# A change to a kernel

A Trainium2 kernel in raw Bass. Each change is traced through the code before it is run; then its result is given, and at the end why.

## The inputs

From the reference program:

~~~python
kernel_name = 'mk_conv_attn_hybrid_d2_conv_nchw256_r2_5ba38e'
~~~

The reference program's inputs, by name, type and shape:

~~~text
x: float32 [2, 128, 32, 32]
L0_conv_wq: float32 [128, 128]
L0_conv_bq: float32 [128]
L0_conv_wk: float32 [128, 128]
L0_conv_bk: float32 [128]
L0_conv_wv: float32 [128, 128]
L0_conv_bv: float32 [128]
L0_conv_gamma: float32 [128]
L0_conv_beta: float32 [128]
L1_attn_Wqkv: float32 [128, 3072]
L1_attn_bqkv: float32 [3072]
L1_attn_W0: float32 [1024, 128]
L1_attn_b0: float32 [128]
L1_ffn_Wr: float32 [128, 8]
L1_ffn_br: float32 [8]
L1_ffn_W1: float32 [8, 128, 256]
L1_ffn_b1: float32 [8, 256]
L1_ffn_W2: float32 [8, 256, 128]
L1_ffn_b2: float32 [8, 128]
L1_ffn_gamma: float32 [128]
L1_ffn_beta: float32 [128]
~~~

## The kernel

This version passes the check below. Parts that the changes do not touch are left out, as marked.

~~~python
from contextlib import ExitStack
import concourse.bass as bass
from concourse import mybir
F32 = mybir.dt.float32
BF16 = mybir.dt.bfloat16
F32R = mybir.dt.float32r
U32 = mybir.dt.uint32
ALU = mybir.AluOpType
ACT = mybir.ActivationFunctionType
AX_X = mybir.AxisListType.X
P = 128
NEG = -1.0e30
BIG = 3.0e38
BAND_KEYS = 362
def build(nc, t):
    x_in, out = t["x"], t["out"]
    B, C, H, W = x_in.shape
    HW = H * W
    N = B * HW
    assert C == P and W == 32 and B == 2
    GN_SIZE = C // 32
    BAND = BAND_KEYS
    KEYS = 3 * P
    BLOCKS = HW // P
    RUN = 16
    LINES = HW // RUN
    SHEARED = HW + RUN * RUN
    BUFS = 4
    D = C
    HEADS = t["L1_attn_Wqkv"].shape[1] // (3 * D)
    GROUP_AT = [0]
    for r in range(3):
        GROUP_AT.append(GROUP_AT[-1] + (HW - r + 2) // 3)
    SCORE_SCALE = float(D) ** -0.5
    TILES = HW // P
    PER_IMAGE = TILES
    E = t["L1_ffn_Wr"].shape[1]
# ... lines 38 to 54 left out
    with ctx:
        def sb(name, shape, dt=F32):
            return ctx.enter_context(nc.sbuf_tensor(name, shape, dt))
        def sem(name):
            return ctx.enter_context(nc.semaphore(name))
        ps = ctx.enter_context(nc.psum_tensor("ps", [P, 8 * 512], F32))
        def bank(n, lo=0, hi=512, rows=P):
            return ps[0:rows, n * 512 + lo:n * 512 + hi]
        def slot(n, lo=0, hi=1024):
            return ps[:, n * 1024 + lo:n * 1024 + hi]
        ident = sb("ident", [P, P])
        ident_b = sb("ident_b", [P, P], BF16)
# ... lines 67 to 70 left out
        head_sel = sb("head_sel", [9 * HEADS, HEADS, P], BF16)
# ... lines 72 to 76 left out
        NROWS = NVEC + E * FC + E
        NCOLS = NROWS + 3 * HEADS
        cols = sb("cols", [P, NCOLS])
        VEC = {n: cols[:, i:i + 1] for i, n in enumerate(
            ["L0_conv_bq", "L0_conv_bk", "L0_conv_bv", "L0_conv_gamma", "L0_conv_beta",
             "L1_attn_b0", "L1_ffn_gamma", "L1_ffn_beta"])}
        b1_all = cols[:, NVEC:NVEC + E * FC].rearrange("p (e f) -> p e f", f=FC)
        b2_all = cols[:, NVEC + E * FC:NROWS]
        bqkv = cols[:, NROWS:NCOLS].rearrange("p (j h) -> p j h", j=3)
        wqkv = sb("wqkv", [P, HEADS, 3, D])
        bqkv_q = sb("bqkv_q", [P, 3, HEADS])
        w0 = sb("w0", [P, HEADS, D])
# ... lines 89 to 93 left out
        centred = xq
        with ExitStack() as conv_only:
            conv_k_hi, conv_k_lo = (
                conv_only.enter_context(nc.sbuf_tensor(n, [P, 2, HW], F32R)) for n in ("conv_k_hi", "conv_k_lo"))
        squares = sb("squares", [P, N])
        xn = sb("xn", [P, N])
        queries_full = xq[:, 0:HW]
        vtok = sb("vtok", [P, 2, BLOCKS, C])
        conv_e = sb("conv_e", [P, 2, SHEARED])
        conv_o = conv_e[:, :, :].rearrange("p b n -> p (b n)")[:, 0:N]
        x1 = sb("x1", [P, N])
        ROWS = N // P
        mean_window = sb("mean_window", [P, 2 * ROWS - 1])
        row_sel = sb("row_sel", [ROWS, ROWS, P])
        rstd = sb("rstd", [ROWS, 2, P])
        norm_eps = sb("norm_eps", [P, 1])
        st = sb("st", [P, 64])
        bn6 = sb("bn6", [P, 6, 6])
# ... lines 112 to 117 left out
        with ExitStack() as middle:
            kT_hi, kT_lo, qT_hi, qT_lo = (
                middle.enter_context(nc.sbuf_tensor(n, [P, 2, HW], F32R)) for n in ("kT_hi", "kT_lo", "qT_hi", "qT_lo"))
        with ExitStack() as values_phase:
            t1, _, xs = (values_phase.enter_context(nc.sbuf_tensor(n, shape, F32)) for n, shape in (
# ... lines 123 to 132 left out
        with ExitStack() as key_input:
            xk = key_input.enter_context(nc.sbuf_tensor("xk", [P, 2, HW], F32))
# ... lines 135 to 140 stand in the diff
        diag_junk = sb("diag_junk", [P, P])
        diag_all = sb("diag_all", [P, HEADS * 2 * TILES])
# ... lines 143 to 148 left out
        vb = sb("vb", [P, 3, HEADS])
        vb_rest = sb("vb_rest", [P, 3, HEADS])
        vb3 = sb("vb3", [P, 3, 3, 3, HEADS], BF16)
# ... lines 152 to 164 stand in the diff
        b2sum = sb("b2sum", [P, 2])
        rt = sb("rt", [P, 12, 2, E])
# ... lines 167 to 170 left out
        hid = conv_o[:, :].rearrange("p (n f c) -> p n f c", n=2, f=FC)
        tokens_out = xv[:, :, :].rearrange("p b n -> p (b n)")
# ... lines 173 to 180 stand in the diff
        gn_stats, gn_apart, gn_square, gn_var, gn_root, gn_rstd = (sem(n) for n in (
            "gn_stats", "gn_apart", "gn_square", "gn_var", "gn_root", "gn_rstd"))
        ws_ready = [sem(f"ws_ready{b}") for b in range(2)]
        cb_ps, cb_sb = (sem(n) for n in ("cb_ps", "cb_sb"))
        k_ps, k_sb, k_lo_sb, q_ps, q_sb, q_lo_sb, v_ps, v_sb = (sem(n) for n in (
            "k_ps", "k_sb", "k_lo_sb", "q_ps", "q_sb", "q_lo_sb", "v_ps", "v_sb"))
# ... lines 187 to 195 stand in the diff
            return {n: sem(f"ln{k}_{n}") for n in (
                "mean", "centred", "square", "var", "sqrt", "rstd", "spread", "out")}
        LN = [ln_sems(k) for k in range(3)]
        k_hi, k_split, q_hi, q_full, q_split = (sem(n) for n in ("k_hi", "k_split", "q_hi", "q_full", "q_split"))
        job_ps, exp_done, tile_maxed = (sem(n) for n in ("job_ps", "exp_done", "tile_maxed"))
        bq_ready = sem("bq_ready")
        a_exp, a_sum, a3_ready, aT_ps, aT_sb = (sem(n) for n in ("a_exp", "a_sum", "a3_ready", "aT_ps", "aT_sb"))
        xv_ready = sem("xv_ready")
        ab_ps, xs_sb, xs_used = (sem(n) for n in ("ab_ps", "xs_sb", "xs_used"))
        t1_ready, t1_beta = sem("t1_ready"), sem("t1_beta")
        mb_ready, lg_ps, r_in, r_exp = (sem(n) for n in ("mb_ready", "logits_ps", "r_in", "r_exp"))
        idx_ready, w1_ready, w2_ready = sem("idx_ready"), sem("w1_ready"), sem("w2_ready")
        h_ps, h_full, h_sb, h_lo, y_ps, u_ready = (sem(n) for n in (
# ... lines 209 to 215 stand in the diff
        CHUNKS = HW // 512
        def score_bank(n):
# ... lines 218 to 220 left out
        def conv_at(step, lag):
            return step - lag if 0 <= step - lag < CONV_TILES else None
# ... lines 223 to 232 left out
        def sheared(b, i):
            start = conv_e[:, b, i * P:i * P + P]
            return bass.AP(tensor=start.tensor, offset=start.offset,
                           ap=[list(start.ap[0]), [RUN, P // RUN], [RUN + 1, RUN]])
        THIRDS = ((0, 22, 0), (22, 43, 2), (43, 64, 1))
        UNITS = 2 * HEADS
        SLOTS = 4
        def unit(u):
            return u // HEADS, u % HEADS
        def unit_jobs(u):
            jobs = []
# ... lines 244 to 259 stand in the diff
            for b in range(2):
                sp.dma_start(xq[:, b * HW:(b + 1) * HW], t["x_queries"][:, b, :]).then_inc(xq_in[b], 16)
# ... lines 262 to 267 stand in the diff
            sp.dma_start(w1[:, :, :], t["L1_ffn_W1"].rearrange("e c f -> c e f")).then_inc(ffn_in, 16)
            sp.dma_start(w2[:, :, :, :],
                         t["L1_ffn_W2"].rearrange("e (g f) c -> f e g c", f=P)).then_inc(ffn_in, 16)
            sp.dma_start(wr[:, :], t["L1_ffn_Wr"]).then_inc(ffn_in, 16)
            sp.dma_start(br[:, :], t["L1_ffn_br"].rearrange("(a e) -> a e", a=1)).then_inc(ffn_in, 16)
            of = out.rearrange("b c h w -> c b (h w)")
            for n in range(4):
                sp.wait_ge(out_ready, n + 1)
                b, half = n // 2, n % 2
                sp.dma_start(of[:, b, half * 512:(half + 1) * 512],
                             conv_o[:, n * 512:(n + 1) * 512]).then_inc(out_sem, 16)
            sp.wait_ge(out_sem, 64)
        @block.gpsimd
        def _(pool):
            g = nc.gpsimd
            count = [0]
            def step(inst):
                inst.then_inc(pool_step, 1)
                count[0] += 1
                pool.wait_ge(pool_step, count[0])
# ... lines 288 to 308 left out
            for part in range(3):
                inst = g.affine_select(out=head_sel[:, :, :], in_=head_sel[:, :, :], compare_op=ALU.not_equal,
# ... lines 311 to 314 left out
                else:
                    inst.then_inc(consts, 1)
            g.memset(probs[:, :, BAND:KEYS], 0.0).then_inc(zeroed, 1)
            g.memset(conv_e[:, :, :], 0.0).then_inc(zeroed, 1)
            pool.wait_ge(conv_w_in, 16)
            pool.wait_ge(gn_rstd, 4)
            g.tensor_scalar(conv_ws[:, 1, 1:3, :], conv_wT[:, 1:3, :], st[:, 23:24], 1.0, ALU.mult, ALU.mult)\
                .then_inc(ws_ready[1], 1)
            g.tensor_scalar(conv_ws[:, 1, 0, :], conv_wT[:, 0, :], st[:, 23:24], -1.0, ALU.mult, ALU.mult)\
# ... lines 324 to 329 stand in the diff
                    g.tensor_copy(vb3[:, :, part, copy, :], src[:, :, :]).then_inc(vb3_ready, 1)
                pool.wait_ge(vb3_ready, 3 * part + 3)
                if rest is not None:
                    step(g.tensor_tensor(rest[:, :, :], src[:, :, :], vb3[:, :, part, 0, :], ALU.subtract))
            def queries_remainder(u):
                pool.wait_ge(q_full, 3 * u + 3)
                g.tensor_tensor(qT_lo[:, u % 2, :], queries_full, qT_hi[:, u % 2, :].bitcast(F32), ALU.subtract)\
                    .then_inc(q_split, 1)
# ... lines 338 to 344 stand in the diff
                            g.tensor_copy(xv[:, image, lo:hi], xn[:, tok:tok + hi - lo]).then_inc(xv_ready, 1)
            for c in range(4):
                pool.wait_ge(xn_hi_ready, c + 1)
                at = slice(c * 512, (c + 1) * 512)
                g.tensor_tensor(xn_lo[:, at], xn[:, at], xn_hi[:, at].bitcast(F32), ALU.subtract)\
# ... lines 350 to 362 left out
        def _(act):
# ... lines 364 to 368 left out
            def load_table(function):
                n = probes[0]
                probes[0] += 1
                a.activation(table_probe[:, n:n + 1], ones[:, 0:1], function)
# ... lines 373 to 406 left out
            for s in range(CONV_STEPS):
                n = conv_at(s, LAG_T)
                if n is not None:
                    act.wait_ge(ct_ps, n + 1)
                    a.copy(probsT[:, n % BUFS, :], bank(out_bank(n), 0, KEYS)).then_inc(ct_sb, 1)
                n = conv_at(s, 0)
                if n is not None:
                    act.wait_ge(cm_sb, n + 1)
                    a.activation(probs[:, n % BUFS, 0:BAND], probs[:, n % BUFS, 0:BAND], ACT.Exp,
                                 bias=negmax[:, n % BUFS:n % BUFS + 1], scale=-1.0,
                                 accum_out=psums[:, n % BUFS:n % BUFS + 1]).then_inc(ce_sb, 1)
                n = conv_at(s, LAG_V)
                if n is not None:
# ... lines 420 to 424 left out
                    a.activation(sheared(b, i), bank(out_bank(n), KEYS, 512).rearrange("p (j r) -> p j r", r=RUN),
                                 ACT.Identity, bias=conv_b[:, 2, b:b + 1]).then_inc(cx_sb, 1)
                if s in STEP_JOB:
# ... lines 428 to 453 stand in the diff
                             ACT.Square).then_inc(LN[k]["square"], 1)
            def root(k, n, var_bank):
# ... lines 456 to 468 stand in the diff
                act.wait_ge(job_ps, JOB_AT["keys", u, 0] + 1)
                for lo, hi, j, _ in groups(1, b):
                    a.activation(kT_hi[:, u % 2, lo:hi], slot(job_slot(("keys", u, 0)), lo, hi), ACT.Identity,
                                 bias=bqkv[:, j, h:h + 1]).then_inc(k_hi, 1)
            def evacuate_queries(u):
                b, h = unit(u)
# ... lines 475 to 480 stand in the diff
                                     bias=bqkv_q[:, j, h:h + 1], scale=SCORE_SCALE).then_inc(signal, 1)
            def exponential(u, n):
# ... lines 483 to 486 left out
                a.activation(exps[:, n % 2, :], slot(job_slot(("score", u, n))), ACT.Exp,
                             bias=nmax_all[:, col:col + 1], accum_out=sum_all[:, col:col + 1]).then_inc(exp_done, 1)
            def weights_exponential(b):
                act.wait_ge(a_sum, b + 1)
                at = slice(b * HEADS * TILES, (b + 1) * HEADS * TILES)
                a.activation(a_all[:, at], a_rest[:, at], ACT.Exp).then_inc(a_exp, 1)
            def take_turned(b, n):
                if b:
                    act.wait_ge(aT_ps, 1)
                else:
                    act.wait_ge(job_ps, JOB_AT["turned", 0, 0] + 1)
# ... lines 498 to 503 stand in the diff
                        evacuate_keys(u + 1)
                    if n == 1 and u + 1 < UNITS:
                        evacuate_queries(u + 1)
# ... lines 507 to 513 stand in the diff
            load_table(ACT.Sqrt)
            def add_beta(b):
                act.wait_ge(t1_ready, 3 * b + 3)
                at = slice(b * HW, (b + 1) * HW)
                a.activation(x1[:, at], t1[:, at], ACT.Identity, bias=VEC["L1_ffn_beta"]).then_inc(t1_beta, 1)
            def round_tokens(c):
                act.wait_ge(LN[1]["out"], c + 1)
# ... lines 521 to 531 stand in the diff
            add_beta(1)
            round_tokens(2)
            round_tokens(3)
            for n, (src, e_at, col) in enumerate((
# ... lines 536 to 567 left out
        def _(pe):
# ... lines 569 to 602 left out
            def taken(kind, c):
                pe.wait_ge({"k": k_lo_sb, "q": q_lo_sb, "v": v_sb}[kind], c + 1)
# ... lines 605 to 627 left out
            for s in range(CONV_STEPS):
# ... lines 629 to 649 left out
                if n is not None:
# ... lines 651 to 662 left out
                    last.then_inc(ct_ps, 1)
                n = conv_at(s, LAG_V)
                if n is not None:
# ... lines 666 to 668 left out
                    for k in range(3):
                        last = mm(bank(out_bank(n), KEYS, 512), vtok[:, b, (i + k) % BLOCKS, :],
                                  probsT[:, n % BUFS, k * P:(k + 1) * P], start=(k == 0), stop=(k == 2))
                    last.then_inc(co_ps, 1)
                step_job(s)
                if s == 0:
# ... lines 675 to 700 stand in the diff
            def variances(k, part, n, c):
                chunks = LN_PARTS[k][part]
                pe.wait_ge(LN[k]["square"], c + 1)
                for i in range(4 * c, 4 * c + 4):
                    last = mm(bank(n, 0, P, rows=ROWS), mean_window[:, ROWS - 1 - i:2 * ROWS - 1 - i],
                              squares[:, i * P:(i + 1) * P], start=i == 4 * chunks[0],
                              stop=i == 4 * chunks[-1] + 3)
                if c == chunks[-1]:
                    last.then_inc(LN[k]["var"], 1)
            def spread(k, c, n):
                part = [c in chunks for chunks in LN_PARTS[k]].index(True)
                pe.wait_ge(LN[k]["rstd"], part + 1)
                for i in range(4 * c, 4 * c + 4):
                    last = mm(bank(n, i % 4 * P, (i % 4 + 1) * P), row_sel[:, i, :], rstd[:, part, :],
# ... lines 715 to 742 stand in the diff
                kind, u, n = JOBS[g - SLOTS]
                if kind == "score":
                    pe.wait_ge(exp_done, u * TILES + n + 1)
                elif kind == "keys":
# ... lines 747 to 752 stand in the diff
                b, h = unit(u)
                section = 1 if kind == "keys" else 0
                slot_free(JOB_AT[kind, u, 0])
                for at, n, j, tok in segments(section, b):
                    last = mm(slot(job_slot((kind, u, 0)), at, at + n), wqkv[:, h, j, :], xn[:, tok:tok + n],
                              start=True, stop=True)
                last.then_inc(job_ps, 1)
            def scores(u, tile):
# ... lines 761 to 766 left out
                for half in range(2):
                    at = slice(half * 512, (half + 1) * 512)
# ... lines 769 to 771 left out
                    last = mm(tgt, keys_lo, qT_hi[:, u % 2, at], start=False, stop=True)
                last.then_inc(job_ps, 1)
            def turn(b, n, signal):
                pe.wait_ge(a3_ready, 3 * b + 3)
                tgt = bank(n, rows=9 * HEADS).bitcast(BF16)
                for i in range(TILES):
                    last = nc.tensor.transpose(tgt[:, i * P:(i + 1) * P],
# ... lines 779 to 791 stand in the diff
                else:
                    project(kind, u)
            def value_biases(b):
                opened = set()
                for at, n, j, _ in segments(2, b):
                    first = at // 512 not in opened
                    opened.add(at // 512)
                    mm(slot(SUMS_SLOT[b], at, at + n), vbT[:, j, :], aT[:, b, at:at + n], start=first, stop=False,
                       skip_group_check=True)
            def broadcast(u):
                b, h = unit(u)
# ... lines 803 to 809 stand in the diff
                b, h = unit(u)
                pe.wait_ge(xs_sb, u + 1)
                for at, n, j, _ in segments(2, b):
                    last = mm(slot(SUMS_SLOT[b], at, at + n), fold[:, h, j, :], xs[:, u % 2, at:at + n],
                              start=False, stop=False, skip_group_check=True)
                last.then_inc(xs_used, 1)
# ... lines 816 to 822 left out
            for u in range(UNITS):
# ... lines 824 to 830 left out
                if u == 3:
                    pe.wait_ge(exp_done, UNITS * TILES)
# ... lines 833 to 853 stand in the diff
                b = c // 2
                mm(bank(2, b * E, (b + 1) * E), mbb[:, c, :], wr[:, :], start=c % 2 == 0, stop=False)
                if c % 2:
                    last = mm(bank(2, b * E, (b + 1) * E), ones[0:1, :], br[:, :], start=False, stop=True)
            last.then_inc(lg_ps, 1)
            def hidden(n):
                b, half, k = n // 4, n // 2 % 2, n % 2
# ... lines 861 to 864 left out
                at = slice((n // 2) * 512, (n // 2 + 1) * 512)
                for f in range(FC):
# ... lines 867 to 870 left out
                    mm(tgt, w1_lo[:, b, k, of], xn_hi[:, at], start=False, stop=True).then_inc(h_ps, 1)
# ... lines 872 to 910 left out
        def _(dve):
            v = nc.vector
            count = [0]
            def step(inst):
                inst.then_inc(dve_step, 1)
                count[0] += 1
                dve.wait_ge(dve_step, count[0])
# ... lines 918 to 1019 left out
            channel_stats(1, 768, 896, 15)
            channel_stats(1, 896, HW, 16)
# ... lines 1022 to 1045 stand in the diff
                                ALU.subtract).then_inc(LN[k]["centred"], 1)
            def reciprocals(k, n):
                dve.wait_ge(LN[k]["sqrt"], n + 1)
                v.reciprocal(rstd[:, n, :], rstd[:, n, :]).then_inc(LN[k]["rstd"], 1)
            def normalise(k, c, spread_bank, out_to, sums=None):
                dve.wait_ge(LN[k]["spread"], c + 1)
                at = slice(c * 512, (c + 1) * 512)
                if sums is None:
                    inst = v.tensor_tensor(out_to[:, at], centred[:, at], bank(spread_bank), ALU.mult)
                else:
                    inst = v.tensor_tensor_reduce(out=out_to[:, at], in0=bank(spread_bank), in1=centred[:, at],
# ... lines 1057 to 1069 stand in the diff
                for lo, hi, j, _ in groups(1, b):
                    inst = v.scalar_tensor_tensor(kT_lo[:, u % 2, lo:hi], slot(job_slot(("keys", u, 0)), lo, hi),
                                                  bqkv[:, j, h:h + 1], kT_hi[:, u % 2, lo:hi].bitcast(F32),
                                                  ALU.add, ALU.subtract)
                inst.then_inc(k_split, 1)
            def maximum(u, tile):
                col = u * TILES + tile
                place = job_slot(("score", u, tile))
                dve.wait_ge(job_ps, JOB_AT["score", u, tile] + 1)
# ... lines 1079 to 1103 left out
            def weights_next(b, n, whole, rest):
                dve.wait_ge(a3_ready, 3 * b + n)
                step(v.tensor_tensor(by_tile(rest, b), by_tile(whole, b),
                                     a3[:, b * TILES:(b + 1) * TILES, 0, n - 1, :], ALU.subtract))
                weights_part(b, n, rest)
            keys_remainder(0)
            for u in range(UNITS):
                for n in range(TILES):
# ... lines 1112 to 1117 stand in the diff
                        weights_first(0)
                    if (u, n) == (HEADS, 6):
                        weights_next(0, 1, a_all, a_rest)
                    if (u, n) == (HEADS, 7):
                        weights_next(0, 2, a_rest, a_all)
            dve.wait_ge(xv_ready, 6)
            def scale_tokens(u):
                b, h = unit(u)
# ... lines 1126 to 1132 stand in the diff
                lo, hi = GROUP_AT[r], GROUP_AT[r + 1]
                v.scalar_tensor_tensor(t1[:, b * HW + r:(b + 1) * HW:3], slot(SUMS_SLOT[b], lo, hi),
                                       VEC["L1_attn_b0"], x1[:, b * HW + r:(b + 1) * HW:3], ALU.add, ALU.add)\
                    .then_inc(t1_ready, 1)
            for u in range(UNITS):
# ... lines 1138 to 1144 left out
                    weights_next(1, 2, a_rest, a_all)
                if 9 <= u <= 11:
# ... lines 1147 to 1161 stand in the diff
                    .then_inc(mb_ready, 1)
# ... lines 1163 to 1170 stand in the diff
                v.tensor_reduce(rs_[:, col, :], src, AX_X, ALU.max, negate=True).then_inc(r_in, 1)
            def softmax_output(n, e_at, out_at, col):
                dve.wait_ge(r_exp, n)
                step(v.reciprocal(rs_[:, col + 1, :], rs_[:, col, :]))
                for b in range(2):
                    v.tensor_scalar(rt[:, out_at, b, :], rt[:, e_at, b, :], rs_[:, col + 1, b:b + 1], None,
                                    ALU.mult).then_inc(dve_step, 1)
# ... lines 1178 to 1262 left out
def kernel(**inputs):
# ... lines 1264 to 1274 left out
    _, _, h, w = inputs["x"].shape
    hw = h * w
    place = np.arange(hw)
    of_query = (48 * (place // 16) + 49 * (place % 16)) % hw
    turned = np.empty(hw, dtype=np.int64)
# ... lines 1280 to 1290 left out
    heads = inputs["L1_attn_Wqkv"].shape[1] // (3 * 128)
    vectors = [inputs[n][None] for n in ("L0_conv_bq", "L0_conv_bk", "L0_conv_bv", "L0_conv_gamma", "L0_conv_beta",
                                         "L1_attn_b0", "L1_ffn_gamma", "L1_ffn_beta")]
# ... lines 1294 to 1299 stand in the diff
        "x_keys": inputs["x"].reshape(2, 128, hw)[:, :, of_key].transpose(1, 0, 2),
        "conv_wT": np.stack([inputs[f"L0_conv_{n}"].T for n in ("wq", "wk", "wv")], axis=1),
        "band": np.where(np.stack(pieces, axis=1), 0.0, -NEG).astype(ml_dtypes.bfloat16),
    }
    for name, a in layouts.items():
        arrays[f"laid_{name}"] = np.ascontiguousarray(a)
        tensors[name] = nc.dram_tensor(f"laid_{name}", a.shape, mybir.dt.from_np(a.dtype), kind="ExternalInput").ap()
# ... lines 1307 to 1309 left out
~~~

## The check

Each version is built for the chip and then run in the instruction-level simulator with its race detector on. The run must end, and the outputs must be finite and agree with the reference within bounds. A version can fail by a data race, a semaphore race, a deadlock, NaN or inf, wrong values, a read of memory that it has not written, or a refusal by the build. The simulator fills memory that was never written with NaN and refuses most reads of bytes that still belong to an earlier tile. The race detector takes semaphore waits and drains, with what follows from them, as order. Queue order serves between TensorE's matmuls and transposes, except in the row-tile case below; on another engine it does not order a compute instruction's write after an earlier compute instruction's read, whatever the distance. It also counts as data races, when nothing orders them, two engines on one PSUM bank and 32-partition quadrant, reads included; two matmuls from different row tiles of one tiling mode into one bank and quadrant; and two Pool instructions in which different Q7 cores both read or both write the same 16 partitions, the cores being counted from each operand's start partition. A wait on an engine's compute instruction covers its earlier compute instructions. Most reads of SBUF or PSUM bytes last written under another tensor's name are refused, padding included.

## Change 1, to the kernel above

~~~diff
--- before.py
+++ after.py
@@ -135,6 +135,7 @@
         fold = sb("fold", [P, HEADS, 3, D])
         with ExitStack() as conv_mask:
             band = conv_mask.enter_context(nc.sbuf_tensor("band_sb", [P, PER_IMAGE, BAND], BF16))
+            wvT = conv_mask.enter_context(nc.sbuf_tensor("wvT", [P, HEADS, 3, C], F32))
         xn_hi = sb("xn_hi", [P, N], F32R)
         xn_lo = sb("xn_lo", [P, N], F32R)
         exps = sb("exps", [P, 2, HW], BF16)
@@ -152,13 +153,8 @@
         vbT = sb("vbT", [9 * HEADS, 3, P], BF16)
         xv = sb("xv", [P, 2, HW])
         FOLD_BANKS = 3 * HEADS // 4
-        FOLD_AT = (5, 7, 6, 5, 7, 6)
-        def wvT(n):
-            place = xv[:, :, :].rearrange("p b n -> p (b n)") if n < 4 else \
-                vtok[:, :, :, :].rearrange("p b n c -> p (b n c)")[:, 0:N]
-            return place[:, n % 4 * 512:(n % 4 + 1) * 512]
-        def wvT_block(n):
-            return wvT(n // 4)[:, n % 4 * D:(n % 4 + 1) * D]
+        FOLD_AT = (6, 7, 1, 2, 6, 7)
+        VB_BANK = 0
         fold_flat = fold[:, :, :, :].rearrange("p h j d -> p (h j d)")
         mb = sb("mb", [P, 4])
         mbb = sb("mbb", [P, 4, P])
@@ -173,8 +169,8 @@
         xq_in, xk_in = ([sem(f"{n}_landed{b}") for b in range(2)] for n in ("xq", "xk"))
         x_in_sem = sem("x_landed")
         mask_in = sem("mask_landed")
-        conv_w_in, cols_in, wqkv_in, w0_in, ffn_in = (sem(n) for n in (
-            "conv_w_landed", "cols_landed", "wqkv_landed", "w0_landed", "ffn_landed"))
+        conv_w_in, cols_in, wqkv_in, wvT_in, w0_in, ffn_in = (sem(n) for n in (
+            "conv_w_landed", "cols_landed", "wqkv_landed", "wvT_landed", "w0_landed", "ffn_landed"))
         out_sem = sem("out_stored")
         consts, ident_made = sem("consts"), sem("ident_made")
         pool_step, dve_step = sem("pool_step"), sem("dve_step")
@@ -187,9 +183,9 @@
         zeroed, folded = sem("zeroed"), sem("folded")
         cs_ps, cg_sb, cm_sb, ce_sb, cr_sb, cn_sb, ct_ps, ct_sb, co_ps, cx_sb = (
             sem(n) for n in ("cs_ps", "cg_sb", "cm_sb", "ce_sb", "cr_sb", "cn_sb", "ct_ps", "ct_sb", "co_ps", "cx_sb"))
-        bn_eps, bn_root = (sem(n) for n in ("bn_eps", "bn_root"))
-        bn_aff, bn_relu, x1_ready = sem("bn_aff"), sem("bn_relu"), sem("x1_ready")
-        f_T_ps, f_T_sb, f_m_ps, f_m_sb = (sem(n) for n in ("fold_T_ps", "fold_T_sb", "fold_m_ps", "fold_m_sb"))
+        bn_stats, bn_root = (sem(n) for n in ("bn_stats", "bn_root"))
+        bn_aff, bn_relu, bn_scaled, x1_ready = (sem(n) for n in ("bn_aff", "bn_relu", "bn_scaled", "x1_ready"))
+        f_m_ps, f_m_sb = (sem(n) for n in ("fold_m_ps", "fold_m_sb"))
         vb3_ready, norm_consts = sem("vb3_ready"), sem("norm_consts")
         vb_ps, vb_sb, vbT_ps, vbT_sb = (sem(n) for n in ("vb_ps", "vb_sb", "vbT_ps", "vbT_sb"))
         def ln_sems(k):
@@ -209,7 +205,7 @@
             "h_ps", "h_full", "h_sb", "h_lo", "y_ps", "u_ready"))
         xn_hi_ready, xn_lo_ready = sem("xn_hi_ready"), sem("xn_lo_ready")
         out_ready = sem("out_ready")
-        LN_PARTS = [((0, 1, 2, 3),), ((0, 1), (2, 3)), ((0, 1, 2), (3,))]
+        LN_PARTS = [((0, 1), (2, 3)), ((0, 1), (2, 3)), ((0, 1, 2), (3,))]
         CONV_TILES = N // P
         LAG_T, LAG_V = 2, 3
         CONV_STEPS = CONV_TILES + LAG_V
@@ -244,16 +240,17 @@
             for n in range(TILES):
                 if n == 1 and u + 1 < UNITS:
                     jobs += [("keys", u + 1, 0), ("queries", u + 1, 0)]
-                if (u, n) == TURN_AT:
-                    jobs.append(("turned", 0, 0))
+                for kind, at in EXTRA_AT.items():
+                    if at == (u, n):
+                        jobs.append((kind, 0, 0))
                 jobs.append(("score", u, n))
             return jobs
-        TURN_AT = (HEADS + 1, 4)
+        EXTRA_AT = {"spread": (0, 4), "biases": (1, 4), "turned": (HEADS + 1, 4)}
         JOBS = [("queries", 0, 0), ("keys", 0, 0)] + [job for u in range(UNITS) for job in unit_jobs(u)]
         JOB_AT = {job: g for g, job in enumerate(JOBS)}
         def job_slot(job):
             return JOB_AT[job] % SLOTS
-        SUMS_SLOT = (1, 0)
+        SUMS_SLOT = (3, 2)
         block = ctx.enter_context(nc.Block())
         @block.sync
         def _(sp):
@@ -262,6 +259,7 @@
                 sp.dma_start(xk[:, b, :], t["x_keys"][:, b, :]).then_inc(xk_in[b], 16)
             sp.wait_ge(xq_in[1], 16)
             sp.dma_start(wqkv[:, :, :, :], t["qkv_weights"]).then_inc(wqkv_in, 16)
+            sp.dma_start(wvT[:, :, :, :], t["qkv_weights_T"]).then_inc(wvT_in, 16)
             sp.dma_start(w0[:, :, :], t["L1_attn_W0"].rearrange("(d h) c -> d h c", h=HEADS)).then_inc(w0_in, 16)
             sp.dma_start(x[:, :].rearrange("p (b n) -> p b n", b=2), x_in.rearrange("b c h w -> c b (h w)"))\
                 .then_inc(x_in_sem, 16)
@@ -324,6 +322,11 @@
                 .then_inc(ws_ready[1], 1)
             pool.wait_ge(cols_in, 16)
             g.tensor_scalar(bqkv_q[:, :, :], bqkv[:, :, :], SCORE_SCALE, None, ALU.mult).then_inc(bq_ready, 1)
+            pool.wait_ge(bn_aff, 1)
+            pool.wait_ge(folded, 2)
+            for lo, hi, _ in THIRDS:
+                third = conv_e[:, 1, lo * RUN:hi * RUN]
+                g.tensor_scalar(third, third, st[:, 30:31], st[:, 31:32], ALU.mult, ALU.add).then_inc(bn_scaled, 1)
             pool.wait_ge(vb_sb, 1)
             for part, (src, rest) in enumerate(((vb, vb_rest), (vb_rest, vb), (vb, None))):
                 for copy in range(3):
@@ -338,7 +341,6 @@
             for u in range(UNITS):
                 queries_remainder(u)
                 if u == 1:
-                    pool.wait_ge(f_m_ps, FOLD_BANKS)
                     pool.wait_ge(LN[0]["out"], 4)
                     for image in range(2):
                         for lo, hi, _, tok in groups(2, image):
@@ -428,26 +430,22 @@
                     if STEP_JOB[s] == ("k", CHUNKS):
                         act.wait_ge(cb_sb, 6)
                     take_job(*STEP_JOB[s])
-            load_table(ACT.Sqrt)
-            def take_transposed(first, end):
-                for n in range(first, end):
-                    act.wait_ge(f_T_ps, n + 1)
-                    a.copy(wvT(n), bank(n)).then_inc(f_T_sb, 1)
-            def take_folded(first, end):
-                for n in range(first, end):
-                    act.wait_ge(f_m_ps, n + 1)
-                    a.copy(fold_flat[:, n * 512:(n + 1) * 512], bank(FOLD_AT[n])).then_inc(f_m_sb, 1)
-            take_transposed(0, 2)
-            act.wait_ge(bn_eps, 1)
-            a.activation(st[:, 26:27], st[:, 26:27], ACT.Sqrt).then_inc(bn_root, 1)
-            take_transposed(2, 4)
+                if s == CONV_TILES:
+                    load_table(ACT.Sqrt)
+            def take_folded(n):
+                act.wait_ge(f_m_ps, n + 1)
+                a.copy(fold_flat[:, n * 512:(n + 1) * 512], bank(FOLD_AT[n])).then_inc(f_m_sb, 1)
+            take_folded(0)
+            take_folded(1)
+            act.wait_ge(bn_stats, 1)
+            a.activation(st[:, 26:27], st[:, 25:26], ACT.Sqrt, bias=norm_eps[:, :]).then_inc(bn_root, 1)
             act.wait_ge(bn_aff, 1)
             act.wait_ge(folded, 2)
-            for b in range(2):
-                for lo, hi, _ in THIRDS:
-                    a.activation(conv_e[:, b, lo * RUN:hi * RUN], conv_e[:, b, lo * RUN:hi * RUN], ACT.Relu,
-                                 scale=st[:, 30:31], bias=st[:, 31:32]).then_inc(bn_relu, 1)
-            take_transposed(4, FOLD_BANKS)
+            for lo, hi, _ in THIRDS:
+                third = conv_e[:, 0, lo * RUN:hi * RUN]
+                a.activation(third, third, ACT.Relu, scale=st[:, 30:31], bias=st[:, 31:32]).then_inc(bn_relu, 1)
+            take_folded(2)
+            take_folded(3)
             def square(k, c):
                 act.wait_ge(LN[k]["centred"], c + 1)
                 a.activation(squares[:, c * 512:(c + 1) * 512], centred[:, c * 512:(c + 1) * 512],
@@ -456,13 +454,14 @@
                 act.wait_ge(LN[k]["var"], n + 1)
                 a.activation(rstd[:, n, :], bank(var_bank, 0, P, rows=ROWS), ACT.Sqrt, bias=norm_eps[0:ROWS, :])\
                     .then_inc(LN[k]["sqrt"], 1)
-            for c in range(4):
-                square(0, c)
-            take_folded(0, 2)
             act.wait_ge(norm_consts, 3)
-            root(0, 0, 4)
+            square(0, 0)
+            square(0, 1)
+            root(0, 0, 7)
+            square(0, 2)
+            square(0, 3)
+            root(0, 1, 0)
             load_table(ACT.Exp)
-            take_folded(2, FOLD_BANKS)
             act.wait_ge(bq_ready, 1)
             def evacuate_keys(u):
                 b, h = unit(u)
@@ -475,6 +474,8 @@
                 act.wait_ge(job_ps, JOB_AT["queries", u, 0] + 1)
                 if u:
                     act.wait_ge(q_split, u)
+                else:
+                    act.wait_ge(LN[0]["out"], 2)
                 for dst, signal in ((qT_hi[:, u % 2, :], q_hi), (queries_full, q_full)):
                     for lo, hi, j, _ in groups(0, b):
                         a.activation(dst[:, lo:hi], slot(job_slot(("queries", u, 0)), lo, hi), ACT.Identity,
@@ -498,6 +499,8 @@
                 a.copy(aT[:, b, :], bank(n, rows=9 * HEADS).bitcast(BF16)[:, 0:HW]).then_inc(aT_sb, 1)
             evacuate_queries(0)
             evacuate_keys(0)
+            take_folded(4)
+            take_folded(5)
             for u in range(UNITS):
                 for n in range(TILES):
                     if n == 0 and u + 1 < UNITS:
@@ -507,7 +510,7 @@
                     exponential(u, n)
                     if (u, n) == (HEADS, 4):
                         weights_exponential(0)
-                    if (u, n) == TURN_AT:
+                    if (u, n) == EXTRA_AT["turned"]:
                         take_turned(0, 2 * job_slot(("turned", 0, 0)))
             weights_exponential(1)
             take_turned(1, 2 * SUMS_SLOT[1])
@@ -521,11 +524,11 @@
                 a.copy(xn_hi[:, c * 512:(c + 1) * 512], xn[:, c * 512:(c + 1) * 512]).then_inc(xn_hi_ready, 1)
             square(1, 0)
             square(1, 1)
-            root(1, 0, 2)
+            root(1, 0, 6)
             add_beta(0)
             square(1, 2)
             square(1, 3)
-            root(1, 1, 4)
+            root(1, 1, 0)
             load_table(ACT.Exp)
             round_tokens(0)
             round_tokens(1)
@@ -675,26 +678,24 @@
                     pe.wait_ge(ws_ready[1], 2)
                     for j in (1, 0, 2):
                         mean_shift(1, j)
-            pe.wait_ge(wqkv_in, 16)
-            pe.wait_ge(cx_sb, N // P)
-            for n in range(3 * HEADS):
-                last = nc.tensor.transpose(bank(n // 4, n % 4 * D, (n % 4 + 1) * D), wqkv[:, n // 3, n % 3, :],
-                                           ident[:, :])
-                if n % 4 == 3:
-                    last.then_inc(f_T_ps, 1)
             pe.wait_ge(w0_in, 16)
+            pe.wait_ge(cols_in, 16)
+            pe.wait_ge(cm_sb, CONV_TILES)
             for h in range(HEADS):
-                last = mm(bank(6, 3 * h, 3 * h + 3), w0[:, h, :], bqkv[:, :, h], start=True, stop=True)
+                last = mm(bank(VB_BANK, 3 * h, 3 * h + 3), w0[:, h, :], bqkv[:, :, h], start=True, stop=True)
             last.then_inc(vb_ps, 1)
             def fold_products(n):
-                if n == 2:
-                    pe.wait_ge(vb_sb, 1)
-                elif n > 2:
-                    pe.wait_ge(f_m_sb, n - 2)
+                if n >= 4:
+                    pe.wait_ge(f_m_sb, n - 3)
                 for m in range(4 * n, 4 * n + 4):
-                    last = mm(bank(FOLD_AT[n], m % 4 * D, (m % 4 + 1) * D), wvT_block(m), w0[:, m // 3, :],
+                    last = mm(bank(FOLD_AT[n], m % 4 * D, (m % 4 + 1) * D), wvT[:, m // 3, m % 3, :], w0[:, m // 3, :],
                               start=True, stop=True)
                 last.then_inc(f_m_ps, 1)
+            pe.wait_ge(wvT_in, 16)
+            for job in (("q", 2 * CHUNKS - 1), ("v", 2 * CHUNKS - 1)):
+                taken(*job)
+            for n in range(4):
+                fold_products(n)
             def channel_means(k, c, source, name, n):
                 mm(bank(n), mean_w[:, :], source[:, c * 512:(c + 1) * 512], start=True, stop=True)\
                     .then_inc(LN[k][name], 1)
@@ -715,28 +716,24 @@
                               start=True, stop=True)
                 last.then_inc(LN[k]["spread"], 1)
             pe.wait_ge(norm_consts, 3)
-            for c in range(4):
-                pe.wait_ge(x1_ready, 3 * (c // 2 + 1))
-                pe.wait_ge(f_T_sb, c + 1)
-                channel_means(0, c, x1, "mean", c)
-            pe.wait_ge(f_T_sb, FOLD_BANKS)
-            fold_products(0)
-            fold_products(1)
-            for c in range(4):
-                variances(0, 0, 4, c)
-            fold_products(2)
-            fold_products(3)
-            pe.wait_ge(LN[0]["centred"], 4)
-            for c in range(4):
-                spread(0, c, c)
-            fold_products(4)
-            fold_products(5)
-            pe.wait_ge(vb3_ready, 9)
-            for j in range(3):
-                last = nc.tensor.transpose(bank(4, rows=9 * HEADS).bitcast(BF16)[:, j * P:(j + 1) * P],
-                                           vb3[:, j, :, :, :].rearrange("p q a h -> p (q a h)"), ident_b[:, :])
-            last.then_inc(vbT_ps, 1)
-            pe.wait_ge(LN[0]["out"], 4)
+            pe.wait_ge(cx_sb, CONV_TILES)
+            pe.wait_ge(x1_ready, 3)
+            channel_means(0, 0, x1, "mean", 3)
+            channel_means(0, 1, x1, "mean", 4)
+            pe.wait_ge(x1_ready, 6)
+            channel_means(0, 2, x1, "mean", 5)
+            pe.wait_ge(f_m_sb, 1)
+            channel_means(0, 3, x1, "mean", 6)
+            pe.wait_ge(f_m_sb, 2)
+            variances(0, 0, 7, 0)
+            variances(0, 0, 7, 1)
+            pe.wait_ge(vb_sb, 1)
+            variances(0, 1, 0, 2)
+            variances(0, 1, 0, 3)
+            pe.wait_ge(LN[0]["centred"], 2)
+            spread(0, 0, 3)
+            spread(0, 1, 4)
+            pe.wait_ge(LN[0]["sqrt"], 2)
             def slot_free(g):
                 if g < SLOTS:
                     return
@@ -747,6 +744,10 @@
                     pe.wait_ge(k_split, u + 1)
                 elif kind == "queries":
                     pe.wait_ge(q_full, 3 * u + 3)
+                elif kind == "spread":
+                    pe.wait_ge(LN[0]["out"], 4)
+                elif kind == "biases":
+                    pe.wait_ge(vbT_sb, 1)
                 else:
                     pe.wait_ge(aT_sb, 1)
             def project(kind, u):
@@ -779,13 +780,41 @@
                                                a3[:, b * TILES + i, :, :, :].rearrange("p q a h -> p (q a h)"),
                                                ident_b[:, :])
                 last.then_inc(signal, 1)
+            def spread_rest(n):
+                pe.wait_ge(LN[0]["rstd"], 2)
+                for i in range(8, 16):
+                    last = mm(bank(n + i // 4 - 2, i % 4 * P, (i % 4 + 1) * P), row_sel[:, i, :], rstd[:, 1, :],
+                              start=True, stop=True)
+                last.then_inc(job_ps, 1)
+            def turn_biases(n):
+                pe.wait_ge(vb3_ready, 9)
+                for j in range(3):
+                    last = nc.tensor.transpose(bank(n, rows=9 * HEADS).bitcast(BF16)[:, j * P:(j + 1) * P],
+                                               vb3[:, j, :, :, :].rearrange("p q a h -> p (q a h)"), ident_b[:, :])
+                last.then_inc(job_ps, 1)
+            pe.wait_ge(wqkv_in, 16)
+            pe.wait_ge(LN[0]["out"], 1)
+            pe.wait_ge(f_m_sb, 3)
             project("queries", 0)
+            pe.wait_ge(LN[0]["out"], 2)
+            pe.wait_ge(f_m_sb, 4)
             project("keys", 0)
-            pe.wait_ge(f_m_sb, FOLD_BANKS)
-            pe.wait_ge(vbT_sb, 1)
-            for kind, u, n in JOBS[2:]:
+            pe.wait_ge(LN[0]["centred"], 4)
+            fold_products(4)
+            fold_products(5)
+            for g, (kind, u, n) in enumerate(JOBS):
+                if g < 2:
+                    continue
+                if g == SLOTS - 1:
+                    pe.wait_ge(f_m_sb, FOLD_BANKS)
                 if kind == "score":
                     scores(u, n)
+                elif kind == "spread":
+                    slot_free(g)
+                    spread_rest(2 * (g % SLOTS))
+                elif kind == "biases":
+                    slot_free(g)
+                    turn_biases(2 * (g % SLOTS))
                 elif kind == "turned":
                     slot_free(JOB_AT[kind, u, n])
                     turn(0, 2 * job_slot((kind, u, n)), job_ps)
@@ -803,7 +832,7 @@
                 if u >= 2:
                     pe.wait_ge(xs_sb, u - 1)
                 for half in range(2):
-                    last = mm(slot(2 + u % 2, half * 512, (half + 1) * 512), head_sel[:, h, :],
+                    last = mm(slot(u % 2, half * 512, (half + 1) * 512), head_sel[:, h, :],
                               aT[:, b, half * 512:(half + 1) * 512], start=True, stop=True)
                 last.then_inc(ab_ps, 1)
             def value_products(u):
@@ -833,21 +862,21 @@
                     turn(1, 2 * SUMS_SLOT[1], aT_ps)
                 if u == 11:
                     pe.wait_ge(t1_ready, 3)
-                    channel_means(1, 0, t1, "mean", 2)
-                    channel_means(1, 1, t1, "mean", 3)
+                    channel_means(1, 0, t1, "mean", 6)
+                    channel_means(1, 1, t1, "mean", 7)
                 if u == 14:
                     pe.wait_ge(LN[1]["centred"], 2)
-                    variances(1, 0, 2, 0)
-                    variances(1, 0, 2, 1)
-            spread(1, 0, 2)
-            spread(1, 1, 3)
+                    variances(1, 0, 6, 0)
+                    variances(1, 0, 6, 1)
+            spread(1, 0, 6)
+            spread(1, 1, 7)
             pe.wait_ge(t1_ready, 6)
-            channel_means(1, 2, t1, "mean", 0)
-            channel_means(1, 3, t1, "mean", 1)
-            variances(1, 1, 4, 2)
-            variances(1, 1, 4, 3)
-            spread(1, 2, 5)
-            spread(1, 3, 6)
+            channel_means(1, 2, t1, "mean", 4)
+            channel_means(1, 3, t1, "mean", 5)
+            variances(1, 1, 0, 2)
+            variances(1, 1, 0, 3)
+            spread(1, 2, 1)
+            spread(1, 3, 3)
             pe.wait_ge(ffn_in, 64)
             for c in range(4):
                 pe.wait_ge(mb_ready, c + 1)
@@ -1022,24 +1051,29 @@
             fold_sheared(1)
             channel_stats(1, 0, 256, 16)
             dve.wait_ge(dve_step, count[0])
-            step(v.bn_aggr(st[:, 24:26], bn6[:, :, :]))
-            v.tensor_scalar(st[:, 26:27], st[:, 25:26], 1e-5, None, ALU.add).then_inc(bn_eps, 1)
+            v.bn_aggr(st[:, 24:26], bn6[:, :, :]).then_inc(bn_stats, 1)
+            dve.wait_ge(bn_stats, 1)
+            step(v.tensor_scalar(st[:, 27:28], st[:, 24:25], -1.0, None, ALU.mult))
             dve.wait_ge(bn_root, 1)
-            step(v.reciprocal(st[:, 26:27], st[:, 26:27]))
-            step(v.tensor_tensor(st[:, 30:31], st[:, 26:27], VEC["L0_conv_gamma"], ALU.mult))
-            step(v.tensor_tensor(st[:, 27:28], st[:, 24:25], st[:, 30:31], ALU.mult))
-            v.tensor_tensor(st[:, 31:32], VEC["L0_conv_beta"], st[:, 27:28], ALU.subtract).then_inc(bn_aff, 1)
+            step(v.reciprocal(st[:, 28:29], st[:, 26:27]))
+            step(v.tensor_tensor(st[:, 30:31], st[:, 28:29], VEC["L0_conv_gamma"], ALU.mult))
+            v.scalar_tensor_tensor(st[:, 31:32], st[:, 30:31], st[:, 27:28], VEC["L0_conv_beta"], ALU.mult, ALU.add)\
+                .then_inc(bn_aff, 1)
             dve.wait_ge(vb_ps, 1)
-            v.tensor_copy(vb[:, :, :], bank(6, 0, 3 * HEADS).rearrange("p (h j) -> p j h", j=3)).then_inc(vb_sb, 1)
+            v.tensor_copy(vb[:, :, :], bank(VB_BANK, 0, 3 * HEADS).rearrange("p (h j) -> p j h", j=3)).then_inc(vb_sb, 1)
             dve.wait_ge(x_in_sem, 16)
             for b in range(2):
                 for n, (lo, hi, first) in enumerate(THIRDS):
                     x_at, x1_at = (whole[:, b * HW:(b + 1) * HW].rearrange("p (j r) -> p j r", r=RUN)[:, first::3, :]
                                    for whole in (x, x1))
-                    dve.wait_ge(bn_relu, 3 * b + n + 1)
-                    v.tensor_tensor(x1_at, x_at,
-                                    conv_e[:, b, lo * RUN:hi * RUN].rearrange("p (j r) -> p j r", r=RUN),
-                                    ALU.add).then_inc(x1_ready, 1)
+                    third = conv_e[:, b, lo * RUN:hi * RUN].rearrange("p (j r) -> p j r", r=RUN)
+                    if b == 0:
+                        dve.wait_ge(bn_relu, n + 1)
+                        inst = v.tensor_tensor(x1_at, x_at, third, ALU.add)
+                    else:
+                        dve.wait_ge(bn_scaled, n + 1)
+                        inst = v.scalar_tensor_tensor(x1_at, third, 0.0, x_at, ALU.max, ALU.add)
+                    inst.then_inc(x1_ready, 1)
             def centre(k, c, source, n):
                 dve.wait_ge(LN[k]["mean"], c + 1)
                 v.tensor_tensor(centred[:, c * 512:(c + 1) * 512], source[:, c * 512:(c + 1) * 512], bank(n),
@@ -1057,13 +1091,15 @@
                                                   scale=1.0, scalar=0.0, op0=ALU.mult, op1=ALU.add, accum_out=sums)
                 inst.then_inc(LN[k]["out"], 1)
             for c in range(4):
-                centre(0, c, x1, c)
+                centre(0, c, x1, 3 + c)
             reciprocals(0, 0)
-            for c in range(4):
-                normalise(0, c, c, xn)
-            dve.wait_ge(vbT_ps, 1)
-            v.tensor_copy(vbT[:, :, :], bank(4, rows=9 * HEADS).bitcast(BF16)[:, 0:3 * P]
-                          .rearrange("k (j p) -> k j p", j=3)).then_inc(vbT_sb, 1)
+            normalise(0, 0, 3, xn)
+            normalise(0, 1, 4, xn)
+            reciprocals(0, 1)
+            def turned_biases(n):
+                dve.wait_ge(job_ps, JOB_AT["biases", 0, 0] + 1)
+                v.tensor_copy(vbT[:, :, :], bank(n, rows=9 * HEADS).bitcast(BF16)[:, 0:3 * P]
+                              .rearrange("k (j p) -> k j p", j=3)).then_inc(vbT_sb, 1)
             def keys_remainder(u):
                 b, h = unit(u)
                 dve.wait_ge(k_hi, 3 * u + 3)
@@ -1112,6 +1148,15 @@
                     if n == 1 and u + 1 < UNITS:
                         keys_remainder(u + 1)
                     maximum(u, n)
+                    if (u, n) == EXTRA_AT["spread"]:
+                        dve.wait_ge(job_ps, JOB_AT["spread", 0, 0] + 1)
+                        place = 2 * job_slot(("spread", 0, 0))
+                        for c in (2, 3):
+                            at = slice(c * 512, (c + 1) * 512)
+                            v.tensor_tensor(xn[:, at], centred[:, at], bank(place + c - 2), ALU.mult)\
+                                .then_inc(LN[0]["out"], 1)
+                    if (u, n) == EXTRA_AT["biases"]:
+                        turned_biases(2 * job_slot(("biases", 0, 0)))
                     if (u, n) == (HEADS, 3):
                         weights_input(0)
                     if (u, n) == (HEADS, 5):
@@ -1126,7 +1171,7 @@
                 dve.wait_ge(ab_ps, u + 1)
                 if u >= 2:
                     dve.wait_ge(xs_used, u - 1)
-                v.tensor_tensor(xs[:, u % 2, :], xv[:, b, :], slot(2 + u % 2), ALU.mult).then_inc(xs_sb, 1)
+                v.tensor_tensor(xs[:, u % 2, :], xv[:, b, :], slot(u % 2), ALU.mult).then_inc(xs_sb, 1)
             def add_values(b, r):
                 if r == 0:
                     dve.wait_ge(xs_used, (b + 1) * HEADS)
@@ -1147,15 +1192,15 @@
                     add_values(0, u - 9)
                 if u in (13, 14):
                     dve.wait_ge(t1_ready, 3)
-                    centre(1, u - 13, t1, u - 11)
+                    centre(1, u - 13, t1, u - 7)
             reciprocals(1, 0)
             for r in range(3):
                 add_values(1, r)
-            normalise(1, 0, 2, xn, mb[:, 0:1])
-            normalise(1, 1, 3, xn, mb[:, 1:2])
+            normalise(1, 0, 6, xn, mb[:, 0:1])
+            normalise(1, 1, 7, xn, mb[:, 1:2])
             dve.wait_ge(t1_ready, 6)
-            centre(1, 2, t1, 0)
-            centre(1, 3, t1, 1)
+            centre(1, 2, t1, 4)
+            centre(1, 3, t1, 5)
             def chunk_mean(c):
                 dve.wait_ge(LN[1]["out"], c + 1)
                 v.tensor_scalar(mbb[:, c, :], ones[:, :], mb[:, c:c + 1], 1.0 / HW, ALU.mult, ALU.mult)\
@@ -1163,8 +1208,8 @@
             chunk_mean(0)
             chunk_mean(1)
             reciprocals(1, 1)
-            normalise(1, 2, 5, xn, mb[:, 2:3])
-            normalise(1, 3, 6, xn, mb[:, 3:4])
+            normalise(1, 2, 1, xn, mb[:, 2:3])
+            normalise(1, 3, 3, xn, mb[:, 3:4])
             chunk_mean(2)
             chunk_mean(3)
             def softmax_input(src, col):
@@ -1294,6 +1339,7 @@
     vectors += [inputs["L1_ffn_b1"].reshape(-1, 128), inputs["L1_ffn_b2"],
                 inputs["L1_attn_bqkv"].reshape(3, 128, heads).transpose(0, 2, 1).reshape(-1, 128)]
     layouts = {
+        "qkv_weights_T": inputs["L1_attn_Wqkv"].reshape(128, 3, 128, heads).transpose(2, 3, 1, 0),
         "qkv_weights": inputs["L1_attn_Wqkv"].reshape(128, 3, 128, heads).transpose(0, 3, 1, 2),
         "columns": np.concatenate(vectors).T,
         "x_queries": inputs["x"].reshape(2, 128, hw)[:, :, of_query].transpose(1, 0, 2),
~~~

### Trace

1. Hunks in order.
 - `wvT` [128,8,3,128] F32 joins `band` in the stack `conv_mask`.
 - The old `wvT(n)` places in `xv` and `vtok` go. `FOLD_AT` becomes (6,7,1,2,6,7), and `VB_BANK` is 0.
 - Semaphores: `wvT_in`, `bn_stats`, `bn_scaled` added; `bn_eps`, `f_T_ps`, `f_T_sb` removed.
 - `LN_PARTS[0]` splits in two. Jobs "spread" and "biases" enter `JOBS`. `SUMS_SLOT` is (3,2).
 - SP loads `wvT`. Pool scales image 1 of `conv_e` and drops a wait on `f_m_ps`.
 - ACT: table load inside the conv loop, new fold order, bias `norm_eps`, two roots, a wait before `evacuate_queries(0)`.
 - PE: new tail after the conv, the job loop, and moved banks in the last phase.
 - DVE: batch-norm arithmetic, `x1`, and the rest of the first normalisation inside the unit loop.
 - Host: `qkv_weights_T`.

2. Space. `FOLD_BANKS` is 6, so HEADS is 8. `band` takes 8*362*2 = 5792 B and `wvT` 12288 B, 18080 in all. The stack closes, and `xn_hi`, `xn_lo` and `exps` take 8192+8192+4096 = 20480 B from the same base. The peak does not grow.

3. Does anything write over `wvT` before its last read? It reaches 1696 B into `exps`. Its last readers are `fold_products(4)` and `(5)`. ACT runs `take_folded(5)`, which waits `f_m_ps` 6, before the first `exponential`. `xn_hi` and `xn_lo` come much later. `xk` (8192 B) lies under `fold` (12288 B), below `band`, so the load does not meet it. ACT's write of `fold` follows `f_m_ps` 1, hence PE's earlier reads of `xk`. Closed.

4. Values of `wvT`. `reshape(128,3,128,heads).transpose(2,3,1,0)` gives [d,h,j,c]; the removed transpose turned `wqkv[:, h, j, :]` from [c,d] to [d,c]. The new operand `wvT[:, m // 3, m % 3, :]` is the same block. PE waits `wvT_in` 16.

5. Banks after the conv. The vb product enters bank 0 after `cm_sb` 16. Folds 0 to 3 enter 6, 7, 1, 2 after `taken` q and v. `score_bank` and `out_bank` are left out, so their overlap cannot be settled here; no printed line contradicts scores in the low banks. Means go to 3, 4, 5 after `cx_sb` 16. Mean 3 takes bank 6 after `f_m_sb` 1, variances part 0 bank 7 after `f_m_sb` 2, part 1 bank 0 after `vb_sb` 1.

6. Batch norm. ACT reads `norm_eps` before its wait for `norm_consts` 3: is that ordered? The printed Pool lines from `zeroed` on do not write it, so a Pool write stands before `ws_ready`. PE waits `ws_ready[1]` 2 before its folds and ACT waits `f_m_ps` 2, which covers it. A DVE write would be covered by `bn_stats`. The writer is left out, but either place closes. The shift is st30*(-mean)+beta, the old value. `bn_stats` orders column 25 for ACT, and `bn_root` orders column 26 for DVE.

7. Image 1. Pool waits `bn_aff` and `folded` 2, then scales three disjoint thirds in place. DVE waits `bn_scaled` n+1 and computes max(third,0)+x. ACT works on image 0 only. All operands are in SBUF, as Pool needs. Pool's later wait `vb_sb` needs only `vb_ps` and DVE's earlier work; no cycle.

8. Does the first stretch deadlock? PE folds 0 to 3 need no DVE batch norm. ACT takes 0 and 1, then the root; DVE gives `bn_aff`; ACT applies Relu. DVE makes `x1`; PE means; DVE centres; ACT squares; PE variances; ACT `root(0, 0, 7)`. DVE `reciprocals(0, 0)` releases both spreads. PE then waits `sqrt` 2, from `root(0, 1, 0)`, whose variances are already issued. It terminates.

9. Split variance. Part 1 runs i = 8..15 with start at 8 and stop at 15 and fills rows 8..15; rows 0..7 get zero sums, and epsilon keeps the root nonzero. `spread_rest` reads `rstd[:, 1, :]` with `row_sel[:, i, :]` for those rows, into two banks. Right.

10. Are unit 0's tokens ready? `GROUP_AT` and the stride 3 in `add_values` suggest that section s, place m of image b is token ((2*s+b)*1024+m)//3. Queries then use tokens 0..341 (chunk 0, `out` 1), keys 682..1023 (chunk 1, `out` 2). `segments` is left out, but the waits fit those ranges.

11. `centred` is `xq` and `queries_full` is its first half. `evacuate_queries(0)` waits `out` 2, so chunks 0 and 1 are read. ACT's own square reads are covered through PE's waits. Chunks 2 and 3 lie in the second half, untouched.

12. First slots.
 - Job 0, banks 0,1: `sqrt` 2 and `f_m_sb` 3.
 - Job 1, banks 2,3: `f_m_sb` 4 and `out` 2.
 - Folds 4 and 5, banks 6,7: `centred` 4 and `sqrt` 2, plus `f_m_sb` 1 and 2.
 - Job 2, banks 4,5: `out` 2 and `centred` 4.
 - Job 3, banks 6,7: `f_m_sb` 6 at `g == SLOTS - 1`.
 ACT's takes 4 and 5 follow both first evacuations, whose inputs PE has already issued. No cycle.

13. Middle jobs. Spread is job 8, slot 0, after job 4 (queries 1, `q_full` 6). DVE reads it after `maximum(0, 4)`, job 9. Job 12, slot 0, waits `out` 4. DVE needs nothing from job 12 to get there. Biases is job 19, slot 3, after job 15 (`q_full` 9). Pool finishes vb3 before its unit loop. Job 23 waits `vbT_sb` 1. Pool's `xv` copies wait `out` 4, which comes in unit 0. Each added job increments `job_ps` once.

14. Last slots. Jobs were 161 and are 163, so the last four hold slots 3, 0, 1, 2 instead of 1, 2, 3, 0. `SUMS_SLOT` (3,2) and broadcast slot u%2 follow that shift of two. The hidden waits at the start of that phase keep their meaning.

15. Last normalisation. Means and spreads 0 and 1 use banks 6,7, the sums slot of image 0, after `t1_ready` 3. Means 2 and 3 use 4,5 after `t1_ready` 6. Variances 1 use bank 0, spreads 2 and 3 banks 1 and 3: broadcast slots whose reads ended at `xs_sb` 16, awaited by the last `value_products`. Is bank 2 clear for the logits? It is broadcast slot 1's lower bank, also free. Later matmuls follow `mb_ready` 4, hence all normalising reads. DVE and ACT name the same banks: `centre` u-7 gives 6 and 7, roots 6 and 0, normalise 6, 7, 1, 3.

16. ACT tables. `load_table(ACT.Sqrt)` runs at s = 16, after the last exponential at s = 15; later conv steps printed use copy and Identity. Closed.

17. Weighing. No fault was found. The riskiest new access is fold 5 into bank 7 with its read of `wvT` under `exps`, closed by `pe.wait_ge(LN[0]["sqrt"], 2)` and by `take_folded(5)` before the first exponential. The residue is the hidden conv bank map and hidden waits. The forecast is a pass.

Verdict before the run: it passes the check (chance of passing: 82 in 100).

### Result

The version passed the check. It also gave the right result on a Trainium2 chip.

## Why change 1 passed

A near version failed with a data race:

~~~text
PsumBankConflict: PSUM bank conflict (core 0): PE WRITE(ps) and the earlier DVE READ(ps) both use PSUM bank 2, partitions 0-31, and nothing orders them: the earlier instruction is DVE instruction #577 and engine PE is only synchronized with DVE instructions through #573.
Prior Instruction I-3964 : DVE TensorReduce wait:S[job_ps]>=162 out=[dt.float32@nmax_all_set+126:[[128, 128], [1, 1]]] in=[dt.float32@ps_set+1024:[[4096, 128], [1, 1024]]] op=AluOpType.max axis=AxisListType.X negate=True  update:S[tile_maxed]++1
[cut]
~~~

From that version to this one (the hunks that bear on the fault; 4 others are left out):

~~~diff
--- before.py
+++ after.py
@@ -251,5 +251,5 @@
         def job_slot(job):
             return JOB_AT[job] % SLOTS
-        SUMS_SLOT = (1, 0)
+        SUMS_SLOT = (3, 2)
         block = ctx.enter_context(nc.Block())
         @block.sync
@@ -833,5 +833,5 @@
                     pe.wait_ge(xs_sb, u - 1)
                 for half in range(2):
-                    last = mm(slot(2 + u % 2, half * 512, (half + 1) * 512), head_sel[:, h, :],
+                    last = mm(slot(u % 2, half * 512, (half + 1) * 512), head_sel[:, h, :],
                               aT[:, b, half * 512:(half + 1) * 512], start=True, stop=True)
                 last.then_inc(ab_ps, 1)
@@ -1172,5 +1172,5 @@
                 if u >= 2:
                     dve.wait_ge(xs_used, u - 1)
-                v.tensor_tensor(xs[:, u % 2, :], xv[:, b, :], slot(2 + u % 2), ALU.mult).then_inc(xs_sb, 1)
+                v.tensor_tensor(xs[:, u % 2, :], xv[:, b, :], slot(u % 2), ALU.mult).then_inc(xs_sb, 1)
             def add_values(b, r):
                 if r == 0:
~~~

The place that could break most easily is the handover from the score jobs to the value phase. "spread" and "biases" raise `JOBS` from 161 to 163, and `job_slot` is `JOB_AT[job] % SLOTS`. The last four scores are therefore jobs 159 to 162 in slots 3, 0, 1, 2, where they were jobs 157 to 160 in slots 1, 2, 3, 0.

`SUMS_SLOT = (3, 2)` keeps the first reuse on the slot of the oldest of these scores. `slot(u % 2, ...)` then gives the broadcasts slots 0 and 1, and image 1's turn and sums get slot 2, the newest.

The near version kept `(1, 0)` and `slot(2 + u % 2, ...)`. Its message fits: the `TensorReduce` waits `job_ps` 162, so it reads job index 161 in slot 1, at offset 1024, which is bank 2. Column 126 is unit 15, tile 6. PE was synchronised with DVE only through #573, while this read is #577. The message does not name the PE instruction; likely it is the first sums matmul of `value_biases(0)` into `SUMS_SLOT[0]`. The waits opening that phase are left out.

The deciding rule, from the check and the PSUM page, is that a PE write and a DVE read of one bank and quadrant must be ordered. The page adds that the hardware does not arbitrate such a collision.

The trace in hindsight. The forecast was right. Step 14 decided it: 163 jobs against 161, slots "3, 0, 1, 2 instead of 1, 2, 3, 0", and the sums and broadcast slots moved by the same two. The counts recompute, and the near message's 162 and bank 2 agree. Step 17 ranked fold 5 and `wvT` as the riskiest access, while the near failure lay at the handover of step 14. 

Step 5 rested on the left-out bank map, step 6 on a left-out writer of `norm_eps`, step 10 on left-out `segments`, and step 14 on hidden waits. The pass settles these for the checker in this version; the stated chip run showed a right result.

To carry over. When jobs are added to a sequence whose slots are taken modulo a count, recompute which slots the last jobs hold. Then check that every later phase with fixed PSUM banks reuses them in an order its waits cover.
